# A change to a kernel

A Trainium2 kernel in raw Bass. Each change is traced through the code before it is run; then its result is given, and at the end why.

## The inputs

From the reference program:

~~~python
kernel_name = 'mk_conv_seq_d2_conv_nchw64_4b49e2'
~~~

The reference program's inputs, by name, type and shape:

~~~text
x: float32 [8, 64, 128, 128]
L0_conv_Wq: float32 [64, 64]
L0_conv_bq: float32 [64]
L0_conv_Wk: float32 [64, 64]
L0_conv_bk: float32 [64]
L0_conv_dw0: float32 [64, 1, 5, 1]
L0_conv_bdw0: float32 [64]
L0_conv_pw0: float32 [64, 64]
L0_conv_bpw0: float32 [64]
L0_conv_g0: float32 [64]
L0_conv_be0: float32 [64]
L0_conv_dw1: float32 [64, 1, 1, 5]
L0_conv_bdw1: float32 [64]
L0_conv_pw1: float32 [64, 64]
L0_conv_bpw1: float32 [64]
L0_conv_g1: float32 [64]
L0_conv_be1: float32 [64]
L0_conv_Wh: float32 [64, 128]
L0_conv_bh: float32 [64]
L0_conv_Wo: float32 [64, 64]
L0_conv_bo: float32 [64]
L0_conv_Wp: float32 [64, 64]
L0_conv_bp: float32 [64]
L0_conv_gn: float32 [64]
L0_conv_bn_: float32 [64]
L1_conv_in_proj_w: float32 [256, 64]
L1_conv_conv_w: float32 [128, 4]
L1_conv_conv_b: float32 [128]
L1_conv_x_proj_w: float32 [36, 128]
L1_conv_dt_proj_w: float32 [128, 4]
L1_conv_dt_proj_b: float32 [128]
L1_conv_A_log: float32 [128, 16]
L1_conv_D: float32 [128]
L1_conv_out_proj_w: float32 [64, 128]
L1_conv_proj_w: float32 [64, 64]
L1_conv_proj_b: float32 [64]
L1_conv_ln_g: float32 [64]
L1_conv_ln_b: float32 [64]
~~~

## The kernel

This version passes the check below. Parts that the changes do not touch are left out, as marked.

~~~python
from contextlib import ExitStack
import numpy as np
import concourse.bass as bass
from concourse import mybir
F32 = mybir.dt.float32
BF16 = mybir.dt.bfloat16
ALU = mybir.AluOpType
ACT = mybir.ActivationFunctionType
AX = mybir.AxisListType
LN_EXP = "natural_log_exp_and_others"
P = 128
B, C, H, W = 8, 64, 128, 128
HP, WP = H // 2, W // 2
N = HP * WP
TB = 512
NQ = N // TB
KT = N // P
MAX_ROW_T = 20
PADH = HP + 4
D = 128
S = 16
TAPS = 4
EPS = 1e-5
INV_STD = float(1.0 / np.sqrt(1.0 + 1e-5))
TILES = B * H * W // TB
TPI = TILES // B
PAIRS = TPI // 2
HEAD = 64
TAIL = 576
LAYOUT = [
    ("ident", 128, 128), ("wqT", 64, 128), ("wkT", 64, 128), ("woT", 64, 64), ("wo", 64, 64), ("wp", 64, 64), ("basis", 64, 63), ("boK", 64, 128),
    ("wpX", 128, 65),
    ("pw0", 64, 64), ("pw1", 64, 64), ("whT0", 64, 128), ("whT1", 64, 128), ("dw", 128, 5),
    ("bdw", 128, 1), ("bq", 128, 1), ("bk", 128, 1), ("bh", 128, 1), ("g0", 64, 1), ("be0", 64, 1),
    ("bpw0", 64, 1), ("g1", 64, 1), ("be1", 64, 1), ("bpw1", 64, 1), ("bo", 128, 64),
    ("gn", 128, 64), ("bn", 128, 64), ("gavg", 64, 64),
    ("inT", 128, 256), ("tapA", 128, 128),
    ("tapB", 128, 128), ("convb", 128, 1), ("xpT", 128, 128), ("xpdt", 4, 128), ("dtT", 4, 128),
    ("dtb", 128, 1), ("Alog", 128, 16), ("Dv", 128, 1), ("outp", 64, 128), ("proj", 64, 64),
    ("projb", 64, 1), ("lng", 64, 1), ("lnb", 64, 1), ("cent", 64, 64), ("eps", 128, 1),
]
AT, _o = {}, 0
for _n, _r, _c in LAYOUT:
    AT[_n] = (_o, _r, _c)
    _o += _c
NCOL = _o
def operand(tile, name):
    o, r, c = AT[name]
    return tile[0:r, o:o + c]
def attention_phase(nc, x, small, sel, zn):
    with ExitStack() as ctx:
        def sb(name, shape, dt=F32):
            return ctx.enter_context(nc.sbuf_tensor(name, shape, dt))
        def psum(name):
            return ctx.enter_context(nc.psum_tensor(name, [P, TB], F32))
        def sem(name):
            return ctx.enter_context(nc.semaphore(name))
        wt = sb("a_small", [P, NCOL])
        w = lambda name: operand(wt, name)
        zeros = sb("a_zeros", [P, C])
        xin = [sb(f"xin{i}", [P, 16, W]) for i in range(2)]
# ... lines 62 to 157 left out
        def _(sp):
            sp.dma_start(wt[:, :], small).then_inc(small_in, 16)
            sp.wait_ge(zeroed, 3)
            sp.dma_start(zn[0:HEAD, :], zeros[0:HEAD, :]).then_inc(pads_out, 16)
            for i in range(TAIL // 64):
                o = HEAD + B * N + 64 * i
                sp.dma_start(zn[o:o + 64, :], zeros[0:64, :]).then_inc(pads_out, 16)
            def load_x(b, first):
                with sp.Fori(0, 4) as c2:
                    for s in range(2):
                        sp.wait_ge(pooled[s], (b * 4 + c2) * 2)
                        for h in range(2):
                            sp.dma_start(xin[s][64 * h:64 * h + 64, :, :].rearrange("p h w -> p (h w)"),
                                         x[b, :, bass.ds((c2 * 2 + s) * 2048, 2048)]).then_inc(x_in[s], 16)
            def store_zn(b):
                with sp.Fori(0, NQ // 2) as j2:
                    for s in range(2):
                        sp.wait_ge(zn_ready[s], b * (NQ // 2) + j2 + 1)
                        dst = zn[bass.ds(HEAD + b * N + (j2 * 2 + s) * TB, TB), :]
                        sp.dma_start(dst.rearrange("(q p) c -> p q c", p=P),
                                     znb[s][:, :, :]).then_inc(zn_out[s], 16)
            load_x(0, True)
            with sp.Fori(0, B - 1) as b:
                load_x(b + 1, False)
                store_zn(b)
            store_zn(B - 1)
            for s in range(2):
                sp.wait_ge(zn_out[s], 16 * B * NQ // 2)
            sp.wait_ge(pads_out, 16 * (1 + TAIL // 64))
        @block.gpsimd
        def _(pool):
            pool.memset(zeros[:, :], 0.0).then_inc(zeroed, 1)
            pool.memset(xb[:, :], 0.0).then_inc(zeroed, 1)
            pool.memset(v[:, :, 2 * C - 1:2 * C], 1.0).then_inc(zeroed, 1)
            pool.wait_ge(zeroed, 3)
            with pool.Fori(0, B) as b:
                pool.wait_ge(tap_h, b * 5)
                pool.wait_ge(v_mm, b * NQ)
                pool.wait_ge(tg_ready, b * 2 * NQ)
                pool.wait_ge(tap_v, b * NQ * 5)
                pool.sem_inc(pool_passed, 1)
                with pool.Fori(0, 4) as c2:
                    for s in range(2):
                        c = c2 * 2 + s
                        pool.wait_ge(x_in[s], (b * 4 + c2 + 1) * 32)
                        pool.wait_ge(pooled[1 - s], (b * 4 + c2 + s) * 2)
                        pool.tensor_tensor(rowsum[:, :, :], xin[s][:, 0:16:2, :], xin[s][:, 1:16:2, :],
                                           ALU.add).then_inc(rows_added, 1)
                        pool.wait_ge(rows_added, (b * 4 + c2) * 2 + s + 1)
                        pool.tensor_tensor(xv[:, bass.ds(2 + c * 8, 8), :], rowsum[0:64, :, 0:W:2],
                                           rowsum[0:64, :, 1:W:2], ALU.add).then_inc(pooled[s], 1)
                        pool.tensor_tensor(xh[:, bass.ds(c * 8, 8), 2:2 + WP], rowsum[64:128, :, 0:W:2],
                                           rowsum[64:128, :, 1:W:2], ALU.add).then_inc(pooled[s], 1)
                yh = yc[64:128, :].rearrange("p (h w) -> p h w", w=WP)
                pool.wait_ge(pooled[0], (b + 1) * 8)
                pool.wait_ge(pooled[1], (b + 1) * 8)
                pool.wait_ge(gelu_done, b * NQ)
                pool.wait_ge(ph_mm, b * NQ)
                pool.wait_ge(setup_v, 4)
                for k in range(5):
                    tap = dwq[64:128, k:k + 1].unsqueeze(2).broadcast_to([64, HP, WP])
                    to = yh if k == 0 else yg[64:128, :].rearrange("p (h w) -> p h w", w=WP)
                    if k >= 2:
                        pool.wait_ge(tap_h, b * 5 + k)
                    pool.tensor_tensor(to, xh[:, :, k:k + WP], tap, ALU.mult).then_inc(tap_h if k == 0 else tap_x, 1)
                    if k > 0:
                        pool.wait_ge(tap_x, b * 4 + k)
                        pool.tensor_tensor(yh, yh, to, ALU.add).then_inc(tap_h, 1)
        @block.vector
        def _(dve):
# ... lines 228 to 247 left out
            def vertical(b, ch):
                yv = yc[0:64, bass.ds(ch * TB, TB)].rearrange("p (h w) -> p h w", w=WP)
                for k in range(5):
                    rows = xv[:, bass.ds(ch * 8 + k, 8), :]
                    if k == 0:
                        dve.wait_ge(gelu_done, b * NQ)
                        dve.tensor_scalar(yv, rows, dwq[0:64, 0:1], None, ALU.mult).then_inc(tap_v, 1)
                    else:
                        dve.wait_ge(tap_v, (b * NQ + ch) * 5 + k)
                        dve.scalar_tensor_tensor(yv, rows, dwq[0:64, k:k + 1], yv, ALU.mult,
                                                 ALU.add).then_inc(tap_v, 1)
            def maxima(g):
                for t in range(32):
                    dve.wait_ge(s1_mm, g * 32 + t + 1)
                    dve.tensor_reduce(mpart[:, t:t + 1], s1[t % 2][:, :], AX.X, ALU.max).then_inc(s1_max, 1)
                    if t % 8 == 7:
                        qb = t // 8
                        dve.wait_ge(s1_max, g * 32 + t + 1)
                        if t == 7:
                            dve.wait_ge(mrow_mm, g)
                        dve.tensor_reduce(mq[:, qb:qb + 1], mpart[:, t - 7:t + 1], AX.X,
                                          ALU.max).then_inc(mq_done, 1)
            def normalise(b, j2, s):
                g = b * NQ + j2 * 2 + s
# ... lines 272 to 297 left out
            def mean(b):
                for s in range(2):
                    dve.wait_ge(pooled[s], (b + 1) * 8)
                dve.wait_ge(tg_ready, b * 2 * NQ)
                dve.tensor_reduce(gsum[0:64, :], xv[:, 2:2 + HP, :], AX.XY, ALU.add).then_inc(gap_v, 1)
                dve.wait_ge(gap_v, b * 3 + 1)
                for half in range(2):
                    dve.tensor_scalar(gapf[64 * half:64 * half + 64, :], gsum[0:64, :], 1.0 / (16 * N), None,
                                      ALU.mult).then_inc(gap_v, 1)
# ... lines 307 to 346 left out
            def middle(g, ch):
                cols = slice(ch * TB, ch * TB + TB)
                dve.wait_ge(kh_done, g + 1)
                dve.tensor_tensor(ka[64:128, cols], kf[64:128, cols], ka[64:128, cols],
                                  ALU.subtract).then_inc(ka_done, 1)
# ... lines 352 to 359 left out
            def exps(g, next_cols, rest):
                for t in range(KT):
                    if t == MAX_ROW_T and next_cols is not None:
                        max_row(g + 1, next_cols)
                    if t == KT - 6 and rest:
                        rstds(g - 1)
                    act.wait_ge(st_mm, g * KT + t + 1)
                    if t >= 4:
                        act.wait_ge(pv_mm, g * (KT // 2) + (t - 4) // 2 + 1)
                    act.activation(prob[t % 4][:, :], st[t % 2][:, :], ACT.Exp).then_inc(exp_done, 1)
            def max_row(g, cols):
                act.wait_ge(mrow_mm, g + 1)
                act.mul(qf[64:65, cols], rb[0:1, :], -1.0).then_inc(mrow_done, 1)
            def outputs(g):
                act.wait_ge(pv_mm, (g + 1) * (KT // 2))
                act.wait_ge(zt_mm, g)
                act.copy(osb[:, :], ob[:, :]).then_inc(o_done, 1)
            def rstds(g):
                act.wait_ge(var_done, g * 4 + 4)
                act.activation(lnv[:, :], mv[:, :, 1], ACT.Ln, bias=w("eps")).then_inc(setup_a, 1)
                act.wait_ge(setup_a, g + 1)
                act.activation(rstd[:, :], lnv[:, :], ACT.Exp, scale=-0.5).then_inc(rstd_done, 1)
            def keys(b, ch):
                g = b * NQ + ch
                act.wait_ge(q_mm, g + 1)
                act.wait_ge(kb_done[ch % 2], b * (NQ // 2) + ch // 2)
                act.activation(sg[ch % 2][:, :], st[ch % 2][:, :], ACT.Sigmoid, bias=w("bq")).then_inc(sig_done, 1)
                if ch > 0:
                    act.wait_ge(kf_done, g)
                    act.copy(ka[:, (ch - 1) * TB:ch * TB], kf[:, (ch - 1) * TB:ch * TB]).then_inc(kh_done, 1)
# ... lines 390 to 435 left out
        def _(pe):
# ... lines 437 to 449 left out
            def score_block(t, j):
                qb, kc = t // 8, t % 8
                q = bass.ds(j * TB + qb * P, P)
                keys = ka[:, kc * TB:kc * TB + TB]
                pe.matmul(s1[t % 2][:, :], qh[:, q], keys, start=True, stop=False)
                pe.matmul(s1[t % 2][:, :], qm[:, q], keys, start=False, stop=True).then_inc(s1_mm, 1)
            def maxima_blocks(g, j, t):
                pe.wait_ge(s1_max, g * 32 + t - 1) if t >= 2 else pe.wait_ge(s1_max, g * 32)
                score_block(t, j)
            def max_rows(g):
                pe.wait_ge(mq_done, g * 4 + 4)
                pe.wait_ge(mrow_done, g)
                for qb in range(4):
                    mm = pe.matmul(rb[0:1, qb * P:qb * P + P], mq[:, qb:qb + 1], w("ident"),
                                   start=True, stop=True)
                mm.then_inc(mrow_mm, 1)
            def project(g):
                pe.wait_ge(o_done, g + 1)
                pe.wait_ge(ln_step, g * 5)
                for qb in range(4):
                    mm = pe.matmul(zt[:, qb, :], osb[:, qb * P:qb * P + P], w("wpX"), start=True, stop=True)
                mm.then_inc(zt_mm, 1)
# ... lines 472 to 475 left out
                    if t < KT:
                        if t >= 2:
                            pe.wait_ge(exp_done, g * KT + t - 1)
                        pe.matmul(st[t % 2][:, :], kf[0:C + 1, t * P:t * P + P], q,
                                  start=True, stop=True).then_inc(st_mm, 1)
                    if ahead and t < KT // 2:
                        for u in (2 * t, 2 * t + 1):
                            maxima_blocks(g + 1, j + 1, u)
                    if ahead and t == MAX_ROW_T - 2:
                        max_rows(g + 1)
                    if behind and t == 3:
                        project(g - 1)
                    if t >= 3 and t % 2 == 1:
                        k = t - 3
                        if k == 0:
                            pe.wait_ge(o_done, g)
                        pe.wait_ge(exp_done, g * KT + k + 2)
                        for half in range(2):
                            mm = pe.matmul(ob[64 * half:64 * half + 64, :], v[:, k + half, C:2 * C],
                                           prob[(k + half) % 4][:, :], start=(k == 0), stop=(k == KT - 2))
                        mm.then_inc(pv_mm, 1)
            with pe.Fori(0, B) as b:
                for ch in range(NQ):
                    g = b * NQ + ch
                    cols = slice(ch * TB, ch * TB + TB)
                    pe.wait_ge(tg_ready, (b * NQ + ch + 1) * 2)
                    pe.wait_ge(kb_done[ch % 2], b * (NQ // 2) + ch // 2)
                    pe.sem_inc(pe_passed, 1)
                    pe.matmul(st[ch % 2][:, :], w("wqT"), tg[0:64, cols], start=True, stop=True).then_inc(q_mm, 1)
                    pe.matmul(s1[ch % 2][:, :], w("wkT"), tg[0:64, cols], start=True, stop=True).then_inc(k_mm, 1)
                    pe.wait_ge(v_done, g)
                    pe.sem_inc(pe_passed, 1)
                    for t in range(4):
                        o = 2 * WP + (ch * 4 + t) * P
                        mm = pe.matmul(vb[:, t * (2 * C - 1):(t + 1) * (2 * C - 1)], xb[0:64, o:o + P], woq[:, :],
                                       start=True, stop=True)
                    mm.then_inc(v_mm, 1)
                for ch in range(NQ):
                    pe.wait_ge(kb_done[ch % 2], (b + 1) * (NQ // 2))
                    pe.wait_ge(gelu_done, b * NQ + ch + 1)
                    pe.wait_ge(qf_done[ch % 2], b * (NQ // 2) + ch // 2)
                    pe.matmul(s1[ch % 2][:, :], wc[:, :], yg[:, ch * TB:ch * TB + TB], start=True,
                              stop=True).then_inc(ph_mm, 1)
                pe.wait_ge(qm_done, (b + 1) * NQ)
                pe.wait_ge(krow, b + 1)
                pe.wait_ge(v_done, (b + 1) * NQ)
                for t in range(32):
                    maxima_blocks(b * NQ, 0, t)
                max_rows(b * NQ)
                chunk(b * NQ, 0, True, False)
                with pe.Fori(1, NQ - 1) as j:
                    chunk(b * NQ + j, j, True, True)
                chunk(b * NQ + NQ - 1, NQ - 1, False, True)
                project(b * NQ + NQ - 1)
K = 14
LEAD = 4
AHEAD = 3
LAG = 3
POOL_B = (4, 12)
NB = len(POOL_B)
OWN = [n for n in range(S) if n not in POOL_B]
DECAYS = sorted(range(S), key=lambda n: n if n in POOL_B else n - LEAD + 0.5)
def mamba_phase(nc, zn, crow, small, sel, up, out):
    with ExitStack() as ctx:
        def sb(name, shape, dt=F32):
            return ctx.enter_context(nc.sbuf_tensor(name, shape, dt))
        def psum(name):
            return ctx.enter_context(nc.psum_tensor(name, [P, TB], F32))
        def sem(name):
            return ctx.enter_context(nc.semaphore(name))
        skip = AT["gavg"][0] - P
        wt = sb("m_small", [P, NCOL - skip])
        def w(name):
            o, r, c = AT[name]
            return wt[0:r, 0:P] if name == "ident" else wt[0:r, o - skip:o - skip + c]
        selb = sb("selb", [96, S, P], BF16)
        tapw = sb("tapw", [P, 2, P])
        wdl = sb("wdl", [P, P])
        wg = sb("wg", [64, 64])
        wf = sb("wf", [P, 64])
        pbc = sb("pbc", [64, 1])
        aexp = sb("aexp", [P, S])
        a = sb("a", [P, S])
        zw = [sb(f"zw{i}", [P, 3, C]) for i in range(2)]
        upw = [sb(f"upw{i}", [P, 4 * P]) for i in range(2)]
        u2 = [sb(f"u2{i}", [P, TB + 4]) for i in range(2)]
        ures = [sb(f"ures{i}", [64, TB]) for i in range(2)]
        xc = [sb(f"xc{i}", [P, TB]) for i in range(2)]
        sz = [sb(f"sz{i}", [P, TB]) for i in range(2)]
        dl = [sb(f"dl{i}", [P, TB]) for i in range(2)]
        du = [sb(f"du{i}", [P, TB]) for i in range(2)]
        bcs = [sb(f"bcs{i}", [96, TB], BF16) for i in range(2)]
        neg = sb("neg", [64, 64], BF16)
        dskip = sb("dskip", [P, P])
        crows = sb("crows", [P, TB])
        ct = crows[96:96 + S + NB, :]
        av = sb("av", [P, TB])
        ev = av
        e1 = sb("e1", [P, TB])
        ed = sb("ed", [P, TB])
        lv = e1
        cv = ed
        l2 = e1
        yb = sb("yb", [P, TB])
        sl = sb("sl", [P, TB])
        sq = sl[0:64, :]
        lnr = sl[64:128, :]
        rs = sb("rs", [64, TB])
        qn = sb("qn", [64, TB])
        so = sb("so", [64, TB])
        ot = [sb(f"ot{i}", [64, TB]) for i in range(2)]
        h = sb("h", [P, S, TB])
        da = sb("da", [P, 8, TB])
        cc = [sb(f"cc{i}", [P, S + NB, TB]) for i in range(2)]
        dbp = sb("dbp", [P, NB, TB])
        pr = sb("pr", [P, 8, TB])
        bbank = [psum(f"bbank{i}") for i in range(4)]
        ybank = psum("ybank")
        pbank = psum("pbank")
        ubank = psum("ubank")
# ... lines 596 to 629 left out
        dl_done = sem("dl_done")
# ... lines 631 to 634 left out
        b_in = [sem(f"b_in{i}") for i in range(2)]
        da_done = sem("da_done")
        scan_done = sem("scan_done")
        prod_done = sem("prod_done")
        sum_mm = sem("sum_mm")
        yb_done = sem("yb_done")
        pc_mm = sem("pc_mm")
# ... lines 642 to 645 left out
        qn_done = sem("qn_done")
        so_done = sem("so_done")
        add_done = sem("add_done")
        out_dma = [sem(f"out_dma{i}") for i in range(2)]
        block = ctx.enter_context(nc.Block())
        @block.sync
        def _(sp):
            sp.dma_start(wt[:, 0:P], small[:, 0:P]).then_inc(small_in, 16)
            sp.dma_start(wt[:, P:], small[:, P + skip:NCOL]).then_inc(small_in, 16)
            sp.dma_start(selb[:, :, :].rearrange("p n m -> p (n m)"), sel).then_inc(small_in, 16)
            def load(tau, t, par):
                for k in range(3):
                    sp.dma_start(zw[par][:, k, :], zn[bass.ds(HEAD + tau * P + 64 * (k - 1), P), :])\
                      .then_inc(zw_in[par], 16)
                sp.dma_start(upw[par][:, :], up[bass.ds(t * P, P), :]).then_inc(zw_in[par], 16)
            def spread(tau, par, count, first):
                sp.wait_ge(ct_done, tau + 1)
                sp.dma_start(crow[par, :].rearrange("(n t) -> n t", t=TB), ct)\
                  .then_inc(c_out[par], 16)
                if not first:
                    sp.wait_ge(prod_done, (tau - 1) * S)
                sp.wait_ge(c_out[par], count * 16)
                for k in range(4):
                    sp.dma_start(cc[par][:, 4 * k:4 * k + 4, :].rearrange("p n t -> p (n t)"),
                                 crow[par:par + 1, 4 * k * TB:(4 * k + 4) * TB].broadcast_to([P, 4 * TB]))\
                      .then_inc(c_in[par][k], 16)
                if not first:
                    sp.wait_ge(dbp_done, (tau - 1) * NB)
                sp.dma_start(cc[par][:, S:S + NB, :].rearrange("p n t -> p (n t)"),
                             crow[par:par + 1, S * TB:(S + NB) * TB].broadcast_to([P, NB * TB]))\
                  .then_inc(b_in[par], 16)
            sp.sem_inc(out_dma[1], 16)
            load(0, 0, 0)
            load(1, 1, 1)
            for tau in (0, 1):
                spread(tau, tau, 1, True)
                sp.wait_ge(u_mm, tau + 1)
                load(tau + 2, tau + 2, tau)
            with sp.Fori(0, B) as b:
                with sp.Fori(0, PAIRS) as i:
                    for s in range(2):
                        g = b * TPI + i * 2 + s
                        spread(g + 2, s, b * PAIRS + i + 2, False)
                        sp.wait_ge(u_mm, g + 3)
                        load(g + 4, i * 2 + s + 4, s)
                        sp.wait_ge(add_done, g + 2)
                        sp.dma_start(out[b, :, bass.ds((i * 2 + s) * TB, TB)], ot[s][:, :])\
                          .then_inc(out_dma[s], 16)
            for s in range(2):
                sp.wait_ge(out_dma[s], 16 * (TILES // 2 + s))
            for s in range(2):
                sp.wait_ge(zw_in[s], 64 * (TILES // 2 + 2))
                for k in range(4):
                    sp.wait_ge(c_in[s][k], 16 * (TILES // 2 + 1))
                sp.wait_ge(b_in[s], 16 * (TILES // 2 + 1))
        @block.gpsimd
        def _(pool):
            def prep(n, tau, par):
                if n == 6:
                    pool.wait_ge(ev_done, tau + 1)
                    pool.wait_ge(ed_done, tau + 1)
                    pool.wait_ge(l2_done, tau)
                    pool.sem_inc(pool_passed, 1)
                    pool.tensor_tensor(cv[:, :], ed[:, :], ev[:, :], ALU.subtract).then_inc(cv_done, 1)
                if n == 7:
                    pool.wait_ge(cv_done, tau + 1)
                    pool.wait_ge(lv_done, tau + 1)
                    pool.wait_ge(dl_done, tau)
                    pool.tensor_tensor(l2[:, :], lv[:, :], cv[:, :], ALU.subtract).then_inc(l2_done, 1)
                if n == 11:
                    pool.wait_ge(dl_done, tau + 1)
                    pool.wait_ge(xc_done, tau + 1)
                    pool.tensor_tensor(du[par][:, :], dl[par][:, :], xc[par][:, :], ALU.mult).then_inc(du_done, 1)
            def post(n, g, s, k):
                if n == 4:
                    residual(g, 1 - s, k)
            def residual(g, par, k):
                pool.wait_ge(so_done, g + 1)
                pool.wait_ge(ures_done, g)
                pool.wait_ge(out_dma[par], k * 16)
                pool.tensor_tensor(ot[par][:, :], so[:, :], ures[par][:, :], ALU.add).then_inc(add_done, 1)
            def inputs(k, g, par, count, first):
                pool.wait_ge(b_in[par], count * 16)
                if not first:
                    pool.wait_ge(scan_done, (g - 1) * S + POOL_B[k] + 1)
                pool.tensor_tensor(dbp[:, k, :], cc[par][:, S + k, :], du[par][:, :], ALU.mult).then_inc(dbp_done, 1)
            def step(n, g, par, count, first):
                c = g * S + n
                if n + 3 in POOL_B:
                    inputs(POOL_B.index(n + 3), g, par, count, first)
                if n % 4 == 0:
                    pool.wait_ge(c_in[par][n // 4], count * 16)
                pool.wait_ge(scan_done, c + 1)
                if not first or n >= 8:
                    pool.wait_ge(sum_mm, c - 7)
                pool.tensor_tensor(pr[:, n % 8, :], h[:, n, :], cc[par][:, n, :], ALU.mult).then_inc(prod_done, 1)
            for n in range(K):
                prep(n, 0, 0)
            for n in range(K):
                step(n, 0, 0, 1, True)
                prep(n, 1, 1)
            with pool.Fori(0, B) as b:
                with pool.Fori(0, PAIRS) as i:
                    for s in range(2):
                        g = b * TPI + i * 2 + s
                        for n in range(K, S):
                            step(n, g, s, None, False)
                        for n in range(K):
                            step(n, g + 1, 1 - s, b * PAIRS + i + s + 1, False)
                            post(n, g, s, b * PAIRS + i)
                            prep(n, g + 2, s)
            residual(TILES, 1, TILES // 2)
        @block.vector
        def _(dve):
            dve.memset(h[:, :, TB - 1:TB], 0.0).then_inc(ini_v, 1)
            dve.memset(qn[:, :], 0.0).then_inc(ini_v, 1)
            dve.memset(ures[1][:, :], 0.0).then_inc(ini_v, 1)
            dve.wait_ge(small_in, 48)
            dve.tensor_tensor(tapw[:, 0, :], w("inT")[:, 0:P], w("tapA"), ALU.mult).then_inc(ini_v, 1)
            dve.tensor_tensor(tapw[:, 1, :], w("inT")[:, 0:P], w("tapB"), ALU.mult).then_inc(ini_v, 1)
            dve.wait_ge(ini_a, 1)
            dve.tensor_scalar(a[:, :], aexp[:, :], -1.0, None, ALU.mult).then_inc(ini_v, 1)
            dve.wait_ge(ini_p, 3)
            dve.tensor_copy(wdl[:, :], bbank[0][:, 0:P]).then_inc(ini_v, 1)
            dve.tensor_copy(wg[:, :], bbank[1][0:64, 0:64]).then_inc(ini_v, 1)
            dve.tensor_copy(pbc[:, :], bbank[2][0:64, 0:1]).then_inc(ini_v, 1)
            dve.wait_ge(ini_p, 4)
            dve.tensor_copy(wf[:, :], bbank[3][:, 0:64]).then_inc(ini_v, 1)
            dve.tensor_scalar(neg[:, :], w("ident")[0:64, 0:64], -1.0, None, ALU.mult).then_inc(ini_v, 1)
            dve.tensor_scalar(dskip[:, :], w("ident"), w("Dv"), None, ALU.mult).then_inc(ini_v, 1)
            dve.memset(u2[0][0:64, 0:2], 0.0).then_inc(ini_v, 1)
            dve.memset(u2[0][64:128, 0:3], 0.0).then_inc(ini_v, 1)
            def prep(n, tau, par, first):
                if n == 10:
                    dve.wait_ge(rv_done, tau + 1)
                    dve.wait_ge(l2_done, tau + 1)
                    if not first:
                        dve.wait_ge(da_done, (tau - 1) * S)
                        dve.wait_ge(du_done, tau - 1)
                    dve.tensor_tensor(dl[par][:, :], l2[:, :], vbank[:, :], ALU.add).then_inc(dl_done, 1)
            def post(n, g, s):
                if n == 3:
                    dve.wait_ge(sum_mm, (g + 1) * S)
                    dve.wait_ge(pc_mm, g)
                    dve.wait_ge(sz_done, g + 1)
                    dve.tensor_tensor(yb[:, :], ybank[:, :], sz[s][:, :], ALU.mult).then_inc(yb_done, 1)
                if n == 12:
                    dve.wait_ge(rs_done, g + 1)
                    dve.wait_ge(so_done, g + 1)
                    dve.scalar_tensor_tensor(qn[:, :], pbank[0:64, :], pbc[:, :], rs[:, :], ALU.add,
                                             ALU.mult).then_inc(qn_done, 1)
            def inputs(n, g, par):
                if n in POOL_B:
                    return
                dve.wait_ge(bb_mm, g * len(OWN) + OWN.index(n) + 1)
                if n == 0:
                    dve.wait_ge(du_done, g + 1)
                dve.tensor_tensor(bbank[n % 4][:, :], bbank[n % 4][:, :], du[par][:, :], ALU.mult)\
                   .then_inc(db_done, 1)
            def step(n, g, par, first):
                c = g * S + n
                if n < S - 1:
                    inputs(n + 1, g, par)
                else:
                    inputs(0, g + 1, 1 - par)
                if n in POOL_B:
                    dve.wait_ge(dbp_done, g * NB + POOL_B.index(n) + 1)
                else:
                    dve.wait_ge(db_done, g * len(OWN) + OWN.index(n) + 1)
                dve.wait_ge(da_done, g * S + DECAYS.index(n) + 1)
                if not first:
                    dve.wait_ge(prod_done, c - S + 1)
                if n in POOL_B:
                    decay, inp = bbank[n % 4][:, :], dbp[:, POOL_B.index(n), :]
                else:
                    decay, inp = da[:, n % 8, :], bbank[n % 4][:, :]
                dve.tensor_tensor_scan(h[:, n, :], decay, inp, h[:, n, TB - 1:TB],
                                       ALU.mult, ALU.add).then_inc(scan_done, 1)
            for n in range(K):
                prep(n, 0, 0, True)
            inputs(0, 0, 0)
            for n in range(K):
                step(n, 0, 0, True)
                prep(n, 1, 1, True)
            with dve.Fori(0, B) as b:
                with dve.Fori(0, PAIRS) as i:
                    for s in range(2):
                        g = b * TPI + i * 2 + s
                        for n in range(K, S):
                            step(n, g, s, True)
                        for n in range(K):
                            step(n, g + 1, 1 - s, False)
                            post(n, g, s)
                            prep(n, g + 2, s, False)
        @block.scalar
        def _(act):
            act.wait_ge(small_in, 48)
            act.preload_act_table_set(LN_EXP)
            act.activation(aexp[:, :], w("Alog"), ACT.Exp).then_inc(ini_a, 1)
            act.wait_ge(ini_v, 14)
            def prep(n, tau, par, count, start, first):
                if n == -1:
                    if not start:
                        act.wait_ge(u2_done, tau * 2)
                        if not first:
                            act.wait_ge(conv_mm, tau - 1)
                            act.wait_ge(z_mm, tau - 1)
                            act.wait_ge(ures_done, tau - 1)
                        act.copy(u2[par][0:64, 0:2], u2[1 - par][0:64, TB:TB + 2]).then_inc(hist_done, 1)
                        act.copy(u2[par][64:128, 0:3], u2[1 - par][64:128, TB:TB + 3]).then_inc(hist_done, 1)
                    act.wait_ge(u_mm, tau + 1)
                    act.copy(u2[par][0:64, 2:2 + TB], ubank[0:64, :]).then_inc(u2_done, 1)
                    if not start:
                        act.wait_ge(hist_done, tau * 2)
                    act.copy(u2[par][64:128, 3:3 + TB], ubank[64:128, :]).then_inc(u2_done, 1)
                if n == 1:
                    act.wait_ge(conv_mm, tau + 1)
                    if not first:
                        act.wait_ge(sum_mm, (tau - 1) * S)
                        act.wait_ge(du_done, tau - 1)
                    act.activation(xc[par][:, :], vbank[:, :], ACT.Silu, bias=w("convb")).then_inc(xc_done, 1)
                    if not start:
                        act.wait_ge(z_mm, tau)
                        if not first:
                            act.wait_ge(yb_done, tau - 2)
                        act.activation(sz[1 - par][:, :], ubank[:, :], ACT.Silu).then_inc(sz_done, 1)
                    if not first:
                        finish(tau - 2)
                    act.preload_act_table_set(LN_EXP)
                if n == 4:
                    act.wait_ge(v_mm, tau + 1)
                    act.wait_ge(cv_done, tau)
                    act.activation(av[:, :], vbank[:, :], ACT.Abs, bias=w("dtb")).then_inc(abs_done, 1)
                    act.wait_ge(bc_mm, tau + 1)
                    if not first:
                        act.wait_ge(bb_mm, (tau - 1) * len(OWN))
                    act.copy(bcs[par][:, :], ubank[0:96, :]).then_inc(hi_done, 1)
                    act.wait_ge(abs_done, tau + 1)
                    act.activation(ev[:, :], av[:, :], ACT.Exp, scale=-1.0).then_inc(ev_done, 1)
                    if not start:
                        act.wait_ge(c_out[1 - par], count * 16)
                    act.copy(ct, ubank[96:96 + S + NB, :]).then_inc(ct_done, 1)
                    act.wait_ge(ev_done, tau + 1)
                    act.wait_ge(dl_done, tau)
                    act.activation(e1[:, :], ev[:, :], ACT.Identity, bias=1.0).then_inc(e1_done, 1)
                    act.wait_ge(l2_done, tau)
                    act.wait_ge(e1_done, tau + 1)
                    act.activation(ed[:, :], e1[:, :], ACT.Identity, bias=-1.0).then_inc(ed_done, 1)
                    act.wait_ge(ed_done, tau + 1)
                    act.activation(lv[:, :], e1[:, :], ACT.Ln).then_inc(lv_done, 1)
                if n == 5:
                    act.activation(vbank[:, :], vbank[:, :], ACT.Relu, bias=w("dtb")).then_inc(rv_done, 1)
                if n == 6:
                    act.wait_ge(rest_mm, tau + 1)
                    act.copy(bcs[par][0:64, :], ubank[0:64, :]).then_inc(mid_done, 1)
                if n == 8:
                    act.wait_ge(last_mm, tau + 1)
                    act.copy(bcs[par][0:32, :], ubank[0:32, :]).then_inc(bcs_done, 1)
            def finish(g):
                act.wait_ge(qn_done, g)
                act.wait_ge(add_done, g)
                act.activation(so[:, :], qn[:, :], ACT.Silu, bias=w("lnb"), scale=w("lng")).then_inc(so_done, 1)
            def post(n, g, s):
                if n == -2:
                    act.wait_ge(u2_done, g * 2 + 2)
                    act.wait_ge(add_done, g)
                    act.copy(ures[s][:, :], u2[s][0:64, 2:2 + TB]).then_inc(ures_done, 1)
                if n == 6:
                    act.wait_ge(pc_mm, g + 1)
                    act.wait_ge(var_mm, g)
                    act.activation(sq, pbank[0:64, :], ACT.Square, bias=pbc[:, :]).then_inc(sq_done, 1)
                if n == 9:
                    act.wait_ge(var_mm, g + 1)
                    act.activation(lnr, pbank[64:128, :], ACT.Ln, bias=w("eps")[64:128, :])\
                       .then_inc(lnr_done, 1)
                    act.wait_ge(lnr_done, g + 1)
                    act.wait_ge(qn_done, g)
                    act.activation(rs[:, :], lnr, ACT.Exp, scale=-0.5).then_inc(rs_done, 1)
            def decay(n, g, par, first):
                c = g * S + n
                if n == 0:
                    act.wait_ge(dl_done, g + 1)
                if n in POOL_B:
                    if not first or n >= 4:
                        act.wait_ge(scan_done, c - 3)
                    to = bbank[n % 4][:, :]
                else:
                    if not first or n >= 8:
                        act.wait_ge(scan_done, c - 7)
                    to = da[:, n % 8, :]
                act.activation(to, dl[par][:, :], ACT.Exp, scale=a[:, n:n + 1]).then_inc(da_done, 1)
            def step(n, g, par, first):
                if n in POOL_B:
                    decay(n, g, par, first)
                if n + LEAD < S:
                    if n + LEAD not in POOL_B:
                        decay(n + LEAD, g, par, first)
                else:
                    decay(n + LEAD - S, g + 1, 1 - par, False)
            for n in range(-2, K):
                prep(n, 0, 0, None, True, True)
            for n in range(LEAD):
                decay(n, 0, 0, True)
            for n in (-2, -1):
                prep(n, 1, 1, 1, False, True)
            for n in range(K):
                step(n, 0, 0, True)
                prep(n, 1, 1, 1, False, True)
            with act.Fori(0, B) as b:
                with act.Fori(0, PAIRS) as i:
                    for s in range(2):
                        g = b * TPI + i * 2 + s
                        for n in range(K, S):
                            step(n, g, s, False)
                            post(n - S, g, s)
                            prep(n - S, g + 2, s, b * PAIRS + i + s + 1, False, False)
                        for n in range(K):
                            step(n, g + 1, 1 - s, False)
                            post(n, g, s)
                            prep(n, g + 2, s, b * PAIRS + i + s + 1, False, False)
            finish(TILES)
        @block.tensor
        def _(pe):
            pe.wait_ge(small_in, 48)
            pe.matmul(bbank[0][:, 0:P], w("xpdt"), w("dtT"), start=True, stop=True).then_inc(ini_p, 1)
            pe.matmul(bbank[1][0:64, 0:64], w("proj"), w("cent"), start=True, stop=True).then_inc(ini_p, 1)
            pe.matmul(bbank[2][0:64, 0:1], w("cent"), w("projb"), start=True, stop=True).then_inc(ini_p, 1)
            pe.wait_ge(ini_v, 9)
            pe.matmul(bbank[3][:, 0:64], w("outp"), wg[:, :], start=True, stop=True).then_inc(ini_p, 1)
            pe.wait_ge(ini_v, 14)
            def prep(n, tau, par, count, start=False):
                if n == -2:
                    pe.wait_ge(zw_in[par], count * 64)
                    pe.wait_ge(bcs_done, tau)
                    pe.wait_ge(ct_done, tau)
                    pe.sem_inc(pe_passed, 1)
                    for k, lo, hi in ((0, 0, P), (1, P, 3 * P), (2, 3 * P, 4 * P)):
                        for half in range(2):
                            mm = pe.matmul(ubank[64 * half:64 * half + 64, lo:hi], zw[par][:, k, :],
                                           upw[par][:, lo:hi], start=True, stop=True)
                    mm.then_inc(u_mm, 1)
                if n == 0:
                    pe.wait_ge(u2_done, tau * 2 + 2)
                    pe.wait_ge(dl_done, tau)
                    pe.matmul(vbank[:, :], tapw[:, 0, :], u2[par][:, 2:2 + TB], start=True, stop=False)
                    pe.matmul(vbank[:, :], tapw[:, 1, :], u2[par][:, 0:TB], start=False, stop=True)\
                      .then_inc(conv_mm, 1)
                    if not start:
                        pe.matmul(ubank[:, :], w("inT")[0:64, P:2 * P], u2[1 - par][0:64, 2:2 + TB], start=True,
                                  stop=True).then_inc(z_mm, 1)
                if n == 3:
                    pe.wait_ge(xc_done, tau + 1)
                    pe.matmul(vbank[:, :], wdl[:, :], xc[par][:, :], start=True, stop=True).then_inc(v_mm, 1)
                    pe.wait_ge(sz_done, tau)
                    pe.matmul(ubank[:, :], w("xpT"), xc[par][:, :], start=True, stop=True).then_inc(bc_mm, 1)
                if n == 5:
                    pe.wait_ge(hi_done, tau + 1)
                    pe.sem_inc(pe_passed, 1)
                    pe.matmul(ubank[0:64, :], neg[:, :], bcs[par][0:64, :], start=False, stop=True,
                              skip_group_check=True).then_inc(rest_mm, 1)
                if n == 7:
                    pe.wait_ge(mid_done, tau + 1)
                    pe.sem_inc(pe_passed, 1)
                    pe.matmul(ubank[0:32, :], neg[0:32, 0:32], bcs[par][0:32, :], start=False, stop=True,
                              skip_group_check=True).then_inc(last_mm, 1)
            def post(n, g):
                if n == 5:
                    pe.wait_ge(yb_done, g + 1)
                    pe.wait_ge(qn_done, g)
                    pe.matmul(pbank[0:64, :], wf[:, :], yb[:, :], start=True, stop=True).then_inc(pc_mm, 1)
                if n == 8:
                    pe.wait_ge(sq_done, g + 1)
                    pe.wait_ge(rs_done, g)
                    pe.sem_inc(pe_passed, 1)
                    pe.matmul(pbank[64:128, :], w("gavg"), sq, start=True, stop=True).then_inc(var_mm, 1)
            def spread_b(n, g, par, first):
                if n in POOL_B:
                    return
                if n == 0:
                    pe.wait_ge(bcs_done, g + 1)
                    pe.wait_ge(mid_done, g + 1)
                if not first or n >= 4:
                    pe.wait_ge(scan_done, g * S + n - 3)
                pe.matmul(bbank[n % 4][:, :], selb[:, n, :], bcs[par][:, :], start=True, stop=True)\
                  .then_inc(bb_mm, 1)
            def add_state(n, g, par=None):
                if n == 0:
                    pe.wait_ge(yb_done, g)
                    pe.wait_ge(xc_done, g + 1)
                    pe.matmul(ybank[:, :], dskip[:, :], xc[par][:, :], start=True, stop=False)
                pe.wait_ge(prod_done, g * S + n + 1)
                pe.matmul(ybank[:, :], w("ident"), pr[:, n % 8, :], start=False, stop=(n == S - 1))\
                  .then_inc(sum_mm, 1)
            def step(n, g, par, first):
                if n + AHEAD < S:
                    spread_b(n + AHEAD, g, par, first)
                else:
                    spread_b(n + AHEAD - S, g + 1, 1 - par, False)
                if n >= LAG:
                    if n > LAG:
                        if n == LAG + 1:
                            add_state(0, g, par)
                        add_state(n - LAG, g)
                elif not first:
                    add_state(n - LAG + S, g - 1)
            for n in range(-2, K):
                prep(n, 0, 0, 1, True)
            for n in range(AHEAD):
                spread_b(n, 0, 0, True)
            for n in (-2, -1):
                prep(n, 1, 1, 1)
            for n in range(K):
                step(n, 0, 0, True)
                prep(n, 1, 1, 1)
            with pe.Fori(0, B) as b:
                with pe.Fori(0, PAIRS) as i:
                    for s in range(2):
                        g = b * TPI + i * 2 + s
                        for n in range(K, S):
# ... lines 1065 to 1070 left out
def program(nc, x, small, sel, up, out):
    zn = nc.dram_tensor("zn_tokens", (HEAD + B * N + TAIL, C), F32, kind="Internal").ap()
    crow = nc.dram_tensor("c_rows", (2, (S + NB) * TB), F32, kind="Internal").ap()
    attention_phase(nc, x, small, sel, zn)
    mamba_phase(nc, zn, crow, small, sel, up, out)
def upsampling():
    pos = np.arange(2 * HP, dtype=np.float32) * np.float32((HP - 1) / (2 * HP - 1))
    lo = np.floor(pos).astype(np.int32)
    hi = np.minimum(lo + 1, HP - 1)
    f = pos - lo.astype(np.float32)
    m = np.zeros((2 * HP, HP), np.float32)
    for i in range(2 * HP):
        m[i, lo[i]] += 1 - f[i]
        m[i, hi[i]] += f[i]
    return m
def centred_basis():
    q = np.zeros((C, C - 1))
    for j in range(1, C):
        q[:j, j - 1] = 1 / np.sqrt(j * (j + 1))
        q[j, j - 1] = -j / np.sqrt(j * (j + 1))
    return q.astype(np.float32)
# ... lines 1092 to 1096 left out
        for r, first in enumerate((-1, 0, 0, 1)):
# ... lines 1098 to 1110 left out
def kernel(**inputs):
    import ml_dtypes
    import concourse.bacc as _bacc
    from concourse.bass_utils import run_bass_kernel_spmd as _run
    a = {n: np.asarray(v) for n, v in inputs.items()}
    l0 = lambda n: a["L0_conv_" + n]
    l1 = lambda n: a["L1_conv_" + n]
    col = lambda v: v.reshape(-1, 1)
    twice = lambda v: np.concatenate([v, v], 0)
    over = lambda v: np.broadcast_to(v.reshape(1, -1), (P, v.size))
    ops, sel, up = constants()
    basis = centred_basis()
# ... lines 1123 to 1126 left out
    tap = l1("conv_w")
    taps = lambda i, j: np.concatenate([np.broadcast_to(tap[:, i], (64, P)), np.broadcast_to(tap[:, j], (64, P))], 0)
    xp = l1("x_proj_w")
    gap = np.zeros((P, 16), np.float32)
    ops.update({
# ... lines 1132 to 1141 left out
        "inT": twice(l1("in_proj_w").T), "tapA": taps(3, 2), "tapB": taps(1, 0), "convb": col(l1("conv_b")),
        "xpT": np.concatenate([xp[4:20].T, gap] * 3 + [xp[20:36].T] + [xp[4 + n:5 + n].T for n in POOL_B] + [gap[:, 0:16 - NB]], 1), "xpdt": xp[0:4], "dtT": l1("dt_proj_w").T,
        "dtb": col(l1("dt_proj_b")), "Alog": l1("A_log"), "Dv": col(l1("D")), "outp": l1("out_proj_w"),
        "proj": l1("proj_w"), "projb": col(l1("proj_b")), "lng": col(l1("ln_g")), "lnb": col(l1("ln_b")),
# ... lines 1146 to 1152 left out
    args = [nc.dram_tensor(n, v.shape, mybir.dt.from_np(v.dtype), kind="ExternalInput").ap()
            for n, v in arrays.items()]
    out = nc.dram_tensor("out", (B, C, H * W), F32, kind="ExternalOutput").ap()
# ... lines 1156 to 1159 left out
~~~

## The check

Each version is built for the chip and then run in the instruction-level simulator with its race detector on. The run must end, and the outputs must be finite and agree with the reference within bounds. A version can fail by a data race, a semaphore race, a deadlock, NaN or inf, wrong values, a read of memory that it has not written, or a refusal by the build. The simulator fills memory that was never written with NaN and refuses most reads of bytes that still belong to an earlier tile. The race detector takes semaphore waits and drains, with what follows from them, as order. Queue order serves between TensorE's matmuls and transposes, except in the row-tile case below; on another engine it does not order a compute instruction's write after an earlier compute instruction's read, whatever the distance. It also counts as data races, when nothing orders them, two engines on one PSUM bank and 32-partition quadrant, reads included; two matmuls from different row tiles of one tiling mode into one bank and quadrant; and two Pool instructions in which different Q7 cores both read or both write the same 16 partitions, the cores being counted from each operand's start partition. A wait on an engine's compute instruction covers its earlier compute instructions. Most reads of SBUF or PSUM bytes last written under another tensor's name are refused, padding included.

## Change 1, to the kernel above

~~~diff
--- before.py
+++ after.py
@@ -1,3 +1,4 @@
+import math
 from contextlib import ExitStack
 import numpy as np
 import concourse.bass as bass
@@ -531,10 +532,12 @@
 LEAD = 4
 AHEAD = 3
 LAG = 3
-POOL_B = (4, 12)
+POOL_B = (10, 15)
+AT_STEP = {2: 0, 10: 1}
 NB = len(POOL_B)
 OWN = [n for n in range(S) if n not in POOL_B]
-DECAYS = sorted(range(S), key=lambda n: n if n in POOL_B else n - LEAD + 0.5)
+TURN = [n if n in POOL_B else n - LEAD + 0.5 for n in range(S)]
+DECAY_AT = [sum(1 + math.floor((TURN[n] - other) / S) for other in TURN) for n in range(S)]
 def mamba_phase(nc, zn, crow, small, sel, up, out):
     with ExitStack() as ctx:
         def sb(name, shape, dt=F32):
@@ -701,18 +704,18 @@
         @block.gpsimd
         def _(pool):
             def prep(n, tau, par):
-                if n == 6:
+                if n == 7:
                     pool.wait_ge(ev_done, tau + 1)
                     pool.wait_ge(ed_done, tau + 1)
                     pool.wait_ge(l2_done, tau)
                     pool.sem_inc(pool_passed, 1)
                     pool.tensor_tensor(cv[:, :], ed[:, :], ev[:, :], ALU.subtract).then_inc(cv_done, 1)
-                if n == 7:
+                if n == 8:
                     pool.wait_ge(cv_done, tau + 1)
                     pool.wait_ge(lv_done, tau + 1)
                     pool.wait_ge(dl_done, tau)
                     pool.tensor_tensor(l2[:, :], lv[:, :], cv[:, :], ALU.subtract).then_inc(l2_done, 1)
-                if n == 11:
+                if n == 12:
                     pool.wait_ge(dl_done, tau + 1)
                     pool.wait_ge(xc_done, tau + 1)
                     pool.tensor_tensor(du[par][:, :], dl[par][:, :], xc[par][:, :], ALU.mult).then_inc(du_done, 1)
@@ -731,8 +734,8 @@
                 pool.tensor_tensor(dbp[:, k, :], cc[par][:, S + k, :], du[par][:, :], ALU.mult).then_inc(dbp_done, 1)
             def step(n, g, par, count, first):
                 c = g * S + n
-                if n + 3 in POOL_B:
-                    inputs(POOL_B.index(n + 3), g, par, count, first)
+                if n in AT_STEP:
+                    inputs(AT_STEP[n], g, par, count, first)
                 if n % 4 == 0:
                     pool.wait_ge(c_in[par][n // 4], count * 16)
                 pool.wait_ge(scan_done, c + 1)
@@ -776,11 +779,11 @@
             dve.memset(u2[0][0:64, 0:2], 0.0).then_inc(ini_v, 1)
             dve.memset(u2[0][64:128, 0:3], 0.0).then_inc(ini_v, 1)
             def prep(n, tau, par, first):
-                if n == 10:
+                if n == 11:
                     dve.wait_ge(rv_done, tau + 1)
                     dve.wait_ge(l2_done, tau + 1)
                     if not first:
-                        dve.wait_ge(da_done, (tau - 1) * S)
+                        dve.wait_ge(da_done, (tau - 2) * S + max(DECAY_AT))
                         dve.wait_ge(du_done, tau - 1)
                     dve.tensor_tensor(dl[par][:, :], l2[:, :], vbank[:, :], ALU.add).then_inc(dl_done, 1)
             def post(n, g, s):
@@ -812,7 +815,7 @@
                     dve.wait_ge(dbp_done, g * NB + POOL_B.index(n) + 1)
                 else:
                     dve.wait_ge(db_done, g * len(OWN) + OWN.index(n) + 1)
-                dve.wait_ge(da_done, g * S + DECAYS.index(n) + 1)
+                dve.wait_ge(da_done, g * S + DECAY_AT[n])
                 if not first:
                     dve.wait_ge(prod_done, c - S + 1)
                 if n in POOL_B:
@@ -861,7 +864,7 @@
                 if n == 1:
                     act.wait_ge(conv_mm, tau + 1)
                     if not first:
-                        act.wait_ge(sum_mm, (tau - 1) * S)
+                        act.wait_ge(sum_mm, (tau - 2) * S + 1)
                         act.wait_ge(du_done, tau - 1)
                     act.activation(xc[par][:, :], vbank[:, :], ACT.Silu, bias=w("convb")).then_inc(xc_done, 1)
                     if not start:
@@ -895,10 +898,10 @@
                     act.activation(lv[:, :], e1[:, :], ACT.Ln).then_inc(lv_done, 1)
                 if n == 5:
                     act.activation(vbank[:, :], vbank[:, :], ACT.Relu, bias=w("dtb")).then_inc(rv_done, 1)
-                if n == 6:
+                if n == 7:
                     act.wait_ge(rest_mm, tau + 1)
                     act.copy(bcs[par][0:64, :], ubank[0:64, :]).then_inc(mid_done, 1)
-                if n == 8:
+                if n == 10:
                     act.wait_ge(last_mm, tau + 1)
                     act.copy(bcs[par][0:32, :], ubank[0:32, :]).then_inc(bcs_done, 1)
             def finish(g):
@@ -910,11 +913,11 @@
                     act.wait_ge(u2_done, g * 2 + 2)
                     act.wait_ge(add_done, g)
                     act.copy(ures[s][:, :], u2[s][0:64, 2:2 + TB]).then_inc(ures_done, 1)
-                if n == 6:
+                if n == 8:
                     act.wait_ge(pc_mm, g + 1)
                     act.wait_ge(var_mm, g)
                     act.activation(sq, pbank[0:64, :], ACT.Square, bias=pbc[:, :]).then_inc(sq_done, 1)
-                if n == 9:
+                if n == 11:
                     act.wait_ge(var_mm, g + 1)
                     act.activation(lnr, pbank[64:128, :], ACT.Ln, bias=w("eps")[64:128, :])\
                        .then_inc(lnr_done, 1)
@@ -998,12 +1001,12 @@
                     pe.matmul(vbank[:, :], wdl[:, :], xc[par][:, :], start=True, stop=True).then_inc(v_mm, 1)
                     pe.wait_ge(sz_done, tau)
                     pe.matmul(ubank[:, :], w("xpT"), xc[par][:, :], start=True, stop=True).then_inc(bc_mm, 1)
-                if n == 5:
+                if n == 6:
                     pe.wait_ge(hi_done, tau + 1)
                     pe.sem_inc(pe_passed, 1)
                     pe.matmul(ubank[0:64, :], neg[:, :], bcs[par][0:64, :], start=False, stop=True,
                               skip_group_check=True).then_inc(rest_mm, 1)
-                if n == 7:
+                if n == 9:
                     pe.wait_ge(mid_done, tau + 1)
                     pe.sem_inc(pe_passed, 1)
                     pe.matmul(ubank[0:32, :], neg[0:32, 0:32], bcs[par][0:32, :], start=False, stop=True,
~~~

### Trace

1. The hunks, in order.
 - `import math`.
 - `POOL_B` becomes (10, 15). `AT_STEP` is added. `DECAYS` is replaced by `TURN` and `DECAY_AT`; with the new `POOL_B`, decays 10 and 15 go to `bbank[2]` and `bbank[3]`.
 - Pool `prep` moves cv, l2 and du to steps 7, 8 and 12.
 - Pool `step` makes its `dbp` inputs at steps 2 and 10.
 - DVE `prep` moves to step 11, with a new `da_done` bound.
 - DVE `step` waits `da_done` at `g * S + DECAY_AT[n]`.
 - ACT's `xc` write waits `sum_mm` at `(tau - 2) * S + 1`.
 - ACT's mid and last copies move to steps 7 and 10.
 - ACT's `sq` and `lnr` move to steps 8 and 11.
 - PE's rest and last matmuls move to steps 6 and 9.

2. Order in which ACT issues decays. `step` calls `decay(n)` when `n in POOL_B`, then `decay(n + LEAD)`. Step 10 gives decay 10 then 14. Step 11 gives none, since 15 is in POOL_B. Steps 12, 13 and 14 give decays 0, 1 and 2 of the next tile. Step 15 gives decay 15 of this tile, then 3 of the next. The steady order is therefore ..., 14, 0', 1', 2', 15, 3', ...; decay 15 of a tile follows three decays of the next.

3. `DECAY_AT` by hand. `TURN` is -3.5, -2.5, -1.5, -0.5, 0.5, 1.5, 2.5, 3.5, 4.5, 5.5, 10, 7.5, 8.5, 9.5, 10.5, 15.
 - n=15: all 16 terms give at least 1, and differences 18.5, 17.5 and 16.5 give 2, so 19. That matches 15 + 3 + 1.
 - n=10: every turn except 10.5 and 15 counts, so 14.
 - n=3: four terms count, and -0.5 - 15 = -15.5 gives 0, so 4.
 - n=0: its own term gives 1, and -18.5/16 floors to -2, giving -1. The sum is 0.
 - n=1: two terms give 2, and -17.5/16 gives -1, so 1.
 - n=2: three terms give 3, and -16.5/16 gives -1, so 2.

4. Are 0, 1 and 2 right in the steady state? For g=1, tile 0 has issued decays 0 to 14, which is 15 increments, and decay 0 of tile 1 is the 16th. The wait is `1 * 16 + 0` = 16, which is right. Decays 1 and 2 come at 17 and 18, decay 15 of tile 0 at 19, and decay 3 of tile 1 at 20 = 16 + 4. All agree. For the last tiles the pattern repeats.

5. Are they right for g=0? The -1 stands for a decay 15 of a previous tile that is still missing. Tile 0 has no predecessor. Start-up runs `for n in range(LEAD): decay(n, 0, 0, True)`, so decays 0, 1, 2 and 3 bring `da_done` to 1, 2, 3 and 4. DVE's scan 0 waits `da_done` >= 0, which is always met; scan 1 waits 1 but needs 2; scan 2 waits 2 but needs 3. Scan 3 waits 4, as it should.

6. Does another wait order scan 0 after decay 0? Scan 0 reads `da[:, 0, :]`, written by ACT's `act.activation(to, dl[par][:, :], ACT.Exp, ...)`.
 - DVE first runs `inputs(0, 0, 0)`: `bb_mm` >= 1 and `du_done` >= 1.
 - `step(0)` then runs `inputs(1, 0, 0)` with `bb_mm` >= 2, and waits `db_done` >= 1.
 - `bb_mm` comes from `spread_b`, which waits `bcs_done` >= 1 and `mid_done` >= 1. Those are ACT copies in `prep` at steps 10 and 7, earlier on ACT's queue than decay 0. A wait on them covers instructions before them, not after.
 - `du_done` comes from Pool, which waits `dl_done` and `xc_done`; both precede decay 0.
 - `prod_done` is skipped because `first` is True.
 No chain reaches decay 0's completion. The read and the write of `da[:, 0, :]` on two engines are unordered.

7. The same for scans 1 and 2. Scan 1 waits `da_done` >= 1, which covers decay 0 only, while it reads `da[:, 1, :]` from decay 1. `inputs(2)` waits `bb_mm` 3, again from start-up spreads. Scan 2's `inputs(3)` waits `bb_mm` 4; that `spread_b(3)` follows PE `prep(-2, 1)` and `prep(-1, 1)`, whose waits are `zw_in`, `bcs_done` 1 and `ct_done` 1, none later than decay 0. Both stay open.

8. Is it a hang or NaN instead? A low wait cannot hang. In time, ACT issues decay 0 right after the copy that raises `bcs_done`, while DVE still waits for a spread matmul and then runs two multiplies before scan 0. The write probably lands first, so values are probably right, but the detector takes only semaphores and drains as order across engines.

9. PSUM banks. Decay 10 writes `bbank[2]` after `scan_done` c-3, which covers scan 6, the last user. Spread 14 waits `g * S + 11`, so scan 10 is done. Decay 15 writes `bbank[3]` after scan 11; spread 3 of the next tile waits `(g + 1) * S`, so scan 15 is done. No conflict here.

10. `dbp`. Slot 0 at Pool step 2 waits for scan 10 of the previous tile, slot 1 at step 10 for scan 15. Both precede in DVE's order what DVE needs from Pool, and Pool at step 10 has already waited for scan 9 of this tile. `du[par]` is rewritten at step 12 after `dl_done`, which follows DVE's scan 15 of the tile that last used it and so its `dbp_done` wait.

11. Relaxed waits. `(tau - 2) * S + 1` on `sum_mm` is the first state add of the tile that last read `xc[par]`; the `dskip` matmul stands before it on PE, where matmuls complete in order, as the Trainium skill's TensorE page states. That is enough. `dl[par]` needs decay 15 of tile tau-2, the increment `(tau - 2) * 16 + 19`; it holds.

12. Moved steps. PE rest 6, ACT mid 7, PE last 9 and ACT last 10 keep their order, and PE's spread 0 of the next tile comes at step 13. Pool cv 7, l2 8, DVE dl 11 and Pool du 12 also run forward. `sq` 8, var 8, `lnr` 11 and qn 12 do likewise. No cycle appears.

13. Weighing. The omitted lines do not touch the chain above, since ACT, DVE and the start-up of PE are printed. The missing predecessor of tile 0 makes three waits one short, on every schedule. The forecast is a data race on `da` between ACT's first decays and DVE's first scans.

Verdict before the run: it fails with a data race (chance of passing: 4 in 100).

### Result

The version failed with a data race.

~~~text
RaceCondition: Single-core race (core 0)
READ(da) without proper synchronization with prior op WRITE(da) which is Activation instruction #2767, but this READ is only synchronized with Activation instructions through #2766.
Prior Instruction I-5621 : ACT Activation wait:S[dl_done]>=1 out=[dt.float32@da_set:[[4096, 128], [1, 512]]] in=[dt.float32@dl0_set:[[512, 128], [1, 512]], 0, dt.float32@a_set:[[16, 128], [1, 1]], 0] func=ActivationFunctionType.Exp  update:S[da_done]++1
Current Instruction I-5086 : DVE TensorScalarPtr wait:S[da_done]>=0 out=[dt.float32@h_set:[[8192, 128], [1, 512]]] in=[dt.float32@da_set:[[4096, 128], [1, 512]], dt.float32@h_set+511:[[8192, 128], [1, 1]], dt.float32@bbank0_set:[[512, 128], [1, 512]]] op0=AluOpType.mult reverse0=False op1=AluOpType.add reverse1=False apply_transpose=False is_tensor_scalar_addr=False is_scalar_tensor_tensor=True is_tensor_tensor_scan=True negate_second_output=False  update:S[scan_done]++1
~~~

## Trying a fix

Steps 5 and 6 found this fault. `DECAY_AT[0]` is 0, hence DVE's `S[da_done]>=0`. ACT's I-5621, Activation #2767, writes `da`, while I-5086 is synchronized only through #2766. Scans 1 and 2 of tile 0 have the same slip; all three need counts 1, 2 and 3.

~~~diff
--- before.py
+++ after.py
@@ -816,5 +816,6 @@
                 else:
                     dve.wait_ge(db_done, g * len(OWN) + OWN.index(n) + 1)
-                dve.wait_ge(da_done, g * S + DECAY_AT[n])
+                decays = max(DECAY_AT[n], n + 1) if first and n < LEAD else DECAY_AT[n]
+                dve.wait_ge(da_done, g * S + decays)
                 if not first:
                     dve.wait_ge(prod_done, c - S + 1)
~~~

Start-up scans 0 to 3 now wait for counts 1, 2, 3 and 4, as ACT issues those decays. ACT issues them without waiting for a scan, so no cycle arises. The loop's `True` calls have n of 14 and 15 and stay unchanged. A hidden fault could lie in the looser `sum_mm` wait, but PE's `v_mm` still orders the later `ct` copy after the last product. Chance of passing: 89 in 100.

The patched version passed the check.

The pass confirms that the counts for tile 0's first scans were the fault; the patched version was not run on a chip. The patch cures it and adds no order beyond each scan's own decay. It changes only start-up scans 0, 1 and 2, so the change is kept whole. The looser `sum_mm` wait and the moved steps ran only together, so no hunk is proven alone.

## Why change 1 failed

The rule is in the code: `da_done` counts ACT's decays in issue order, so a scan that relies on it must wait for at least its own decay's place in that order.

In the first kernel, `DECAYS.index(n) + 1` gave 1 for n=0. There the latest turn, 12, came before the next tile's 12.5, so no decay of one tile fell behind the next tile's first.

The Trainium skill's architecture page calls unsynchronised access by two engines to the same memory a real hazard. Here two DVE multiplies precede scan 0, so the write may well land first; the effect on a chip is unclear and not run.

The trace in hindsight. The forecast was right, by the reported cause. Step 5 decided it: "DVE's scan 0 waits `da_done` >= 0, which is always met". Step 6 then followed `bb_mm`, `db_done` and `du_done` and found none that reaches decay 0.

Step 3, whose `DECAY_AT` entries give the three low counts, holds on a recount.

Step 8's view that the write probably lands first is a timing guess that no chip run shows. Steps 9 to 12 cleared the other hunks. The patched version passes without altering those lines, so the checker finds no fault in them together.

To carry over. When a semaphore target for a software-pipelined loop is computed from a steady-state order that wraps between iterations, evaluate it for the first iteration too, where increments from a preceding iteration do not exist.
